# A change to a kernel

A Trainium2 kernel in raw Bass. Each change is traced through the code before it is run; then its result is given, and at the end why.

## The inputs

The reference program's inputs, by name, type and shape:

~~~text
x: float32 [4, 256, 128]
cond_1024: float32 [4, 128]
L0_cond_W_mod: float32 [128, 768]
L0_cond_b_mod: float32 [768]
L0_cond_W_qkv: float32 [128, 3072]
L0_cond_W_out: float32 [1024, 128]
L0_cond_b_out: float32 [128]
L0_cond_W1: float32 [128, 512]
L0_cond_b1: float32 [512]
L0_cond_W2: float32 [512, 128]
L0_cond_b2: float32 [128]
L1_cond_w_norm1: float32 [128]
L1_cond_t1_w1: float32 [128, 128]
L1_cond_t1_b1: float32 [128]
L1_cond_t1_w2: float32 [128, 256]
L1_cond_t1_b2: float32 [256]
L1_cond_w_norm2: float32 [128]
L1_cond_t2_w1: float32 [128, 128]
L1_cond_t2_b1: float32 [128]
L1_cond_t2_w2: float32 [128, 256]
L1_cond_t2_b2: float32 [256]
L1_cond_wq: float32 [128, 128]
L1_cond_bq: float32 [128]
L1_cond_wk: float32 [128, 128]
L1_cond_bk: float32 [128]
L1_cond_wv: float32 [128, 128]
L1_cond_bv: float32 [128]
L1_cond_wo: float32 [128, 128]
L1_cond_bo: float32 [128]
L1_cond_w_gate: float32 [128, 512]
L1_cond_w_up: float32 [128, 512]
L1_cond_w_down: float32 [512, 128]
L2_cond_wi: float32 [128, 128]
L2_cond_ni: float32 [128]
L2_cond_wf: float32 [128, 128]
L2_cond_nf: float32 [128]
L2_cond_wg: float32 [128, 128]
L2_cond_ng: float32 [128]
L2_cond_wo: float32 [128, 128]
L2_cond_no_: float32 [128]
L2_cond_gn: float32 [128]
L2_cond_wm1: float32 [1024, 128]
L2_cond_nm1: float32 [128]
L2_cond_wm2: float32 [128, 512]
L2_cond_nm2: float32 [512]
L2_cond_wa0: float32 [128, 128]
L2_cond_na0: float32 [128]
L2_cond_wa1: float32 [1152, 128]
L2_cond_na1: float32 [128]
L2_cond_wa2: float32 [128, 576]
L2_cond_na2: float32 [576]
L2_cond_wa3: float32 [768, 128]
L2_cond_ba3: float32 [768]
L2_cond_na3: float32 [128]
L2_cond_wr: float32 [768]
L2_cond_wa4: float32 [768, 768]
L2_cond_ba4: float32 [768]
L2_cond_na4: float32 [768]
L3_cond_norm_g: float32 [128]
L3_cond_norm_b: float32 [128]
L3_cond_Wq: float32 [128, 128]
L3_cond_bq: float32 [128]
L3_cond_Wk: float32 [128, 128]
L3_cond_bk: float32 [128]
L3_cond_Wv: float32 [128, 128]
L3_cond_bv: float32 [128]
L3_cond_emb_W: float32 [128, 256]
L3_cond_emb_b: float32 [256]
L3_cond_sn_g: float32 [128]
L3_cond_sn_b: float32 [128]
L3_cond_out_W: float32 [128, 128]
L3_cond_out_b: float32 [128]
~~~

## The kernel

This version passes the check below. Parts that the changes do not touch are left out, as marked.

~~~python
import concourse.bass as bass
import numpy as np
from concourse import mybir
from contextlib import ExitStack
F32 = mybir.dt.float32
BF16 = mybir.dt.bfloat16
F32R = mybir.dt.float32r
ALU = mybir.AluOpType
ACT = mybir.ActivationFunctionType
AX = mybir.AxisListType.X
P = 128
NB, SEQ = 4, 256
QT = SEQ // P
TT_ = NB * QT
TOK = NB * SEQ
H = 16
DH0, DH1 = 64, 8
INNER = H * DH0
FF = 512
ADA = 576
AC = 96
OUT6 = 6 * P
MAGIC = 12582912.0
def columns(sizes):
    at, n = {}, 0
    for name, size in sizes:
        at[name] = (n, n + size)
        n += size
    return at, n
W0, W0N = columns([("mod", 768), ("qkv", 3 * INNER), ("out", INNER), ("w1", FF), ("w2", FF)])
W1, W1N = columns([("t1w1", P), ("t1w2", 2 * P), ("t2w1", P), ("t2w2", 2 * P), ("qkv", 3 * P), ("wo", P),
                   ("gate", FF), ("up", FF), ("down", FF)])
W2, W2N = columns([("wa0", P), ("wa1", 2 * ADA), ("wa3", OUT6), ("wa4", 6 * OUT6), ("wi", P), ("wf", P),
# ... lines 34 to 42 left out
QUANT = [("wa0", P * P), ("wa1", 2 * ADA * P), ("wa2", ADA * P), ("wa3", OUT6 * P), ("wa4", OUT6 * OUT6),
         ("wi", P * P), ("wf", P * P), ("wg", P * P), ("wo", P * P), ("wm1", 2 * FF * P), ("wm2", FF * P)]
QI = {name: n for n, (name, _) in enumerate(QUANT)}
TABLES = [("cos", QT * 2 * DH1), ("sin", QT * 2 * DH1), ("ident", P), ("blocks", P),
          ("sel", NB * P), ("inv_n", 11), ("pick", 4)]
def cond_seq_kernel(nc, x, w0, w1, w2, wa2, w3, col, row, adr, tab, out):
    ctx = ExitStack()
    with ctx:
        sems = {}
        def S(name):
            if name not in sems:
                sems[name] = ctx.enter_context(nc.semaphore(name))
            return sems[name]
        def sb(name, shape, dt=F32):
            return ctx.enter_context(nc.sbuf_tensor(name, shape, dt))
        w0s, w1s, w3s = sb("w0s", [P, W0N]), sb("w1s", [P, W1N]), sb("w3s", [P, W3N])
        w2s = sb("w2s", [P, W2N])
# ... lines 60 to 66 left out
        ones = sb("ones", [P, P])
        halves = sb("halves", [P, 8])
        def part(t, at, name, a=0, b=None):
            s, e = at[name]
            return t[:, s + a:(e if b is None else s + b)]
# ... lines 72 to 87 left out
        def views(area, *named):
            found, n = [], 0
            for shape in named:
                size = int(np.prod(shape))
                v = area[:, n:n + size]
                if len(shape) > 1:
                    names = "abc"[:len(shape)]
                    v = v.rearrange(f"p ({' '.join(names)}) -> p {' '.join(names)}",
                                    **{k: d for k, d in zip(names, shape)})
                found.append(v)
                n += size
            return found
# ... lines 100 to 103 left out
        wsum = sb("wsum", [P, len(QUANT)])
        wpart = sb("wpart", [P, 6])
        wclip = sb("wclip", [P, len(QUANT)])
        wscale = sb("wscale", [P, len(QUANT)])
# ... lines 108 to 114 left out
        with ExitStack() as ctx_area:
# ... lines 116 to 119 left out
            mrow = placed("mrow", [P, 2, SEQ], F32R)
        vtm = vpad[:, 16:].rearrange("p (t h d) -> p t h d", t=TT_, d=32)
        LAYER1_END = 8 * TOK + 16 + TT_ * H * 32 + 4 * P + 2 * SEQ
        AREA = H * SEQ + 8 * SEQ + QT * INNER + 3 * QT * SEQ + 2 * QT * SEQ + QT * INNER + 8 * SEQ
        area = sb("area", [P, AREA])
        areab = area[:, :].bitcast(BF16)
        qk, turned = views(area[:, LAYER1_END:], (2, 2 * P), (2 * P,))
        mcol, = views(w0s[:, TOK:], (2, QT * P))
        mcol = mcol.rearrange("p s (q c) -> p s q c", q=QT)
        qT, kT, vs, pT = views(area[:, :], (2, 8 * SEQ), (2, 8 * SEQ), (2, QT * INNER), (4, QT * SEQ))
        prob, aT = views(big[:, :], (4, QT * SEQ), (8 * SEQ,))
        more, = views(ta.rearrange("p t d -> p (t d)"), (2, QT * SEQ))
        qT, kT = (v.rearrange("p s (c k) -> p s c k", c=8) for v in (qT, kT))
        vs = vs.rearrange("p s (k d) -> p s k d", k=QT)
        pT, prob, more = (v.rearrange("p s (k q) -> p s k q", k=QT) for v in (pT, prob, more))
        prob = [prob[:, n] for n in range(4)] + [more[:, n] for n in range(2)]
        aT = aT.rearrange("p (c q) -> p c q", c=8)
        par, fT, fTm = views(area[:, :], (NB, OUT6), (TOK,), (TT_, P))
        U_AT = NB * OUT6 + TOK + TT_ * P
        u3, = views(area[:, U_AT:], (2, 3 * 4 * P))
        u3 = u3.rearrange("p h (j t d) -> p h j t d", j=3, t=4)
        hidn, = views(area[:, U_AT:], (TT_, FF))
        JUNK_AT = U_AT + TT_ * FF
        junk, qi, qiT, hq, hqT = views(areab[:, 2 * JUNK_AT:], (2, FF), (3, TT_, P), (3, TOK), (QT, FF), (2, 4, P))
        CTX_AT = JUNK_AT + (2 * FF + 2 * 3 * TOK + QT * FF + 2 * 4 * P) // 2
        ctx3, = views(area[:, CTX_AT:], (NB, P))
        NORMS_AT = CTX_AT + NB * P
        dev2, sq, top2, am2, qs = views(area[:, NORMS_AT:], (11, TT_), (11, TT_), (2, 12), (2, 12), (2, 12))
# ... lines 148 to 151 left out
        av = xT[:, :].rearrange("p (s n) -> p s n", s=2)
        qka = big[:, :].rearrange("p (s i t d) -> p s i t d", s=2, i=2, t=QT)
        junk1, = views(tb[:, 4:8, :].rearrange("p t d -> p (t d)").bitcast(BF16), (2, FF))
# ... lines 155 to 160 stand in the diff
        bank = [ctx.enter_context(nc.psum_tensor(f"bank{i}", [P, 512], F32)) for i in range(8)]
        bankb = [b[:, :].bitcast(BF16) for b in bank]
        block = ctx.enter_context(nc.Block())
# ... lines 164 to 169 left out
        DEVIATIONS = {"n1a": (1e-5, P), "n1b": (1e-5, P), "n2a": (1e-6, P), "h2": (1e-8, P), "oo": (1e-5, P),
# ... lines 171 to 174 left out
        NORMS = ["n0a", "n0b", "n1a", "n1b", "n3", "n3y"]
# ... lines 176 to 184 left out
        ADA_SHAPE = {"wa0": (1, P, P), "wa1": (1, P, 2 * ADA), "wa2": (6, AC, P), "wa3": (1, P, OUT6),
                     "wa4": (6, P, OUT6)}
        PAIRS = NB * H // 2
# ... lines 188 to 204 stand in the diff
            at = ch * {"wa0": P, "wa1": 2 * ADA, "wa2": P, "wa3": OUT6, "wa4": OUT6}[name] + lo
            width = P if name == "wa0" else 384
            t, base = (wa2q, 0) if name == "wa2" else (w2q, W2[name][0])
            start = 2 * (base + at // width * width) + at % width
            return t[:, start:start + hi - lo]
        def splits(width):
            return [(lo, min(lo + 384, width)) for lo in range(0, width, 384)]
# ... lines 212 to 243 left out
        def ring_free(entry):
# ... lines 245 to 247 left out
            kind, n, s = RING[k]
            if kind == "AP":
                return "ada_piece", ada_pieces(ADA_NAMES[n]) + s + 1
# ... lines 251 to 259 stand in the diff
            b, j = i // UNITS, i % UNITS
            if j < 4:
                return "a0_qv", 8 * b + j + 1
# ... lines 263 to 273 stand in the diff
            t = qka[:, b % 2, i].rearrange("p t (h r d) -> p (t h) r d", r=4, d=DH1)
            t = t[:, :, low::2, :] if i == 0 else t[:, :, 2 * low:2 * low + 2, :]
            return t.bitcast(dt) if dt is not F32 else t
# ... lines 277 to 281 left out
        def part_place(n):
            b, i, c = n // 4, n // 2 % 2, n % 2
            return (qaT, kaT)[i][:, 2 * c:2 * c + 2, b * SEQ:(b + 1) * SEQ]
# ... lines 285 to 289 left out
        def _(sp):
            sp.dma_start(cols[:, :], col).then_inc(S("col_in"), 16)
            sp.dma_start(xs[:, :, :], x.rearrange("(t p) d -> p t d", p=P)).then_inc(S("x_in"), 16)
            sp.dma_start(part(w0s, W0, "mod"), w0[:, 0:768]).then_inc(S("wmod_in"), 16)
            sp.dma_start(tabs[:, :], tab).then_inc(S("tab_in"), 16)
            for i in range(3):
                lo, hi = 768 + i * INNER, 768 + (i + 1) * INNER
                sp.dma_start(w0s[:, lo:hi], w0[:, lo:hi]).then_inc(S(("wq0_in", "wk0_in", "wv0_in")[i]), 16)
            sp.dma_start(rows[:, :], row[0, :].partition_broadcast(P)).then_inc(S("row_in"), 16)
            sp.dma_start(w0s[:, 768 + 3 * INNER:W0N], w0[:, 768 + 3 * INNER:W0N]).then_inc(S("w0_in"), 16)
            sp.dma_start(w1s[:, :], w1).then_inc(S("w1_in"), 16)
            sp.dma_start(w3s[:, :], w3).then_inc(S("w3_in"), 16)
            sp.dma_start(w2s[:, :], w2).then_inc(S("w2_in"), 16)
            sp.dma_start(wa2s[:, :], wa2).then_inc(S("w2_in"), 16)
            sp.dma_start(adrs[:, :], adr).then_inc(S("adr_in"), 16)
            for half in range(2):
                sp.wait_ge(S("result"), half + 1)
# ... lines 307 to 310 left out
        def _(pool):
            pool.memset(halves[:, :], -0.5).then_inc(S("const"), 1)
            pool.memset(ones[:, :], 1.0).then_inc(S("const"), 1)
            pool.memset(magic[:, 0:1], MAGIC).then_inc(S("magic"), 1)
            pool.memset(magic[:, 1:2], -MAGIC).then_inc(S("magic"), 1)
# ... lines 316 to 318 left out
            def normalised(p):
                pool.wait_ge(S("a0_rec"), p + 1)
                for n in (2 * p, 2 * p + 1):
                    pool.tensor_tensor(prob[n % SLOTS], prob[n % SLOTS],
                                       rrec0[:, n % 4, :].unsqueeze(2).to_broadcast([P, QT, SEQ]), ALU.mult
                                       ).then_inc(S("a0_nrm"), 1)
            def batch_rstd(b):
                pool.wait_ge(S("a0_variance"), b + 1)
# ... lines 327 to 333 stand in the diff
            pool.memset(vpad[:, :], 0.0).then_inc(S("v_zero"), 1)
# ... lines 335 to 340 stand in the diff
                    r = dev2[:, n, 4 * half:4 * half + 4]
                    if tag in STATS:
                        pool.wait_ge(S("stats"), nth(STATS, tag, half))
                        pool.tensor_scalar(r, mv[:, 4 * half:4 * half + 4, 1], eps, None, ALU.add
                                           ).then_inc(S("variance"), 1)
                    else:
                        pool.wait_ge(S("squared"), nth(SQUARED, tag, half))
                        pool.tensor_scalar(r, sq[:, n, 4 * half:4 * half + 4], 1.0 / width, eps, ALU.mult,
# ... lines 349 to 355 stand in the diff
                src, dst = part(w2s, W2, name), part(l2q, L2Q, name)
                pool.tensor_scalar(src, src, wscale[:, j:j + 1], MAGIC, ALU.mult, ALU.add).then_inc(S("wq_step"), 1)
                pool.wait_ge(S("wq_step"), steps[0] + 1)
                pool.tensor_scalar(src, src, MAGIC, 1.0, ALU.subtract, ALU.min).then_inc(S("wq_step"), 1)
                pool.wait_ge(S("wq_step"), steps[0] + 2)
                steps[0] += 2
                pool.tensor_scalar(dst, src, -1.0, None, ALU.max).then_inc(S("l2q"), 1)
            BEHIND = {"wa0": ("wi", "wf"), "wa1": ("wg", "wo"), "wa2": ("wm1",), "wa3": ("wm2",)}
            pool.wait_ge(S("x_ready"), 2)
            for c, (name, width) in enumerate(ADA_DEVIATIONS.items()):
                pool.wait_ge(S("ada_square"), c + 1)
                pool.tensor_scalar(a4s[:, 2:3], a4s[:, 2:3], 1.0 / width, 1e-6 if name == "wr" else 1e-8, ALU.mult,
# ... lines 368 to 372 left out
            deviation("n1b")
            for tag in list(DEVIATIONS)[2:]:
                if tag != "hh":
                    deviation(tag)
                else:
                    for t in range(TT_):
                        pool.wait_ge(S("m2_h"), t + 1)
                        pool.tensor_tensor(hidn[:, t, :], big[:, t * FF:(t + 1) * FF], part(rows, ROW, "nm2"),
                                           ALU.mult).then_inc(S("m2_hn"), 1)
# ... lines 382 to 384 left out
        def _(act):
            def acti(o, i, f, **kw):
                return nc.scalar.activation(o, i, f, **kw)
            act.wait_ge(S("col_in"), 16)
            acti(silu_c[:, :], part(cols, COL, "c"), ACT.Silu).then_inc(S("silu_c"), 1)
# ... lines 390 to 394 left out
            def squares(tag, half, src, into):
# ... lines 396 to 398 left out
                for t in half_of(half):
                    m = acti(into[:, half, (t % 4) * P:(t % 4 + 1) * P], src(t), ACT.Square,
# ... lines 401 to 405 left out
            def take_unit(i):
                b, j = i // UNITS, i % UNITS
                act.wait_ge(S("a0_unit"), i + 1)
                src = bank[unit_bank(i)][:, :]
                if j < 4:
                    acti(qT[:, b % 2, 2 * j:2 * j + 2, :], src.rearrange("p (c q) -> p c q", c=2), ACT.Copy,
                         scale=float(DH0) ** -0.5).then_inc(S("a0_qv"), 1)
                elif j >= 8:
                    u = j - 8
                    acti(vs[:, b % 2, u // 2, u % 2 * 512:(u % 2 + 1) * 512], src, ACT.Copy).then_inc(S("a0_qv"), 1)
            def exponents(n):
                act.wait_ge(S("a0_max"), n + 1)
                if n >= SLOTS:
                    act.wait_ge(S("a0_T"), n - SLOTS + 1)
                for q in range(QT):
# ... lines 421 to 432 stand in the diff
                src = wa2s[:, lo:lo + n] if name == "wa2" else part(w2s, W2, name, lo, lo + n)
                if u == 0:
                    act.wait_ge(S("magic"), 2)
                    act.wait_ge(S("wscale"), 1)
                if u >= 2:
                    act.wait_ge(S("wq"), u - 1)
                acti(rounded_at[u % 2][0:r, 0:n], src, ACT.Identity, scale=wscale[0:r, j:j + 1], bias=magic[0:r, 0:1]
                     ).then_inc(S("wq_round"), 1)
            def signs(u):
                name, lo, n = PIECES[u]
                r = AC if name == "wa2" else P
                act.wait_ge(S("wq_round"), u + 1)
                acti((wa2q if name == "wa2" else w2q)[:, 2 * (lo + (0 if name == "wa2" else W2[name][0])):][:, 0:n],
# ... lines 446 to 469 stand in the diff
                     bias=part(cols, COL, ("t1b1", "t2b1")[i])).then_inc(S("hid1"), 1)
            for half in range(2):
                modulated("n0b", half, lambda b: mod0[:, 4, b:b + 1], lambda b: mod0[:, 3, b:b + 1])
            for u in range(8):
                act.wait_ge(S("m0_hmm"), u + 1)
                j, half = u % 4, u // 4
                acti(big[:, j * TOK + half * 512:j * TOK + half * 512 + 512], bank[u][:, :], ACT.Gelu,
                     bias=part(cols, COL, "b1", j, j + 1)).then_inc(S("m0_h"), 1)
            act.wait_ge(S("x_ready"), 1)
            squares("n1a", 0, lambda t: xs[:, t, :], junk1)
            act.wait_ge(S("ada_cols"), 1)
            modulated("n1a", 0, lambda b: ada1[:, 0, b:b + 1], lambda b: ada1[:, 1, b:b + 1])
            act.wait_ge(S("x_ready"), 2)
            squares("n1a", 1, lambda t: xs[:, t, :], junk1)
            modulated("n1a", 1, lambda b: ada1[:, 0, b:b + 1], lambda b: ada1[:, 1, b:b + 1])
            def high_parts(b):
                for i, x_ in enumerate((ta, tb)):
                    if b >= 2:
                        act.wait_ge(S("a1_part"), 4 * (b - 2) + 2 * (i + 1))
                    acti(hi_of(b, i), x_[:, b * QT:(b + 1) * QT, :].rearrange("p t (h d) -> p (t h) d", d=DH1)
                         .unsqueeze(2).to_broadcast([P, QT * H, 2, DH1]), ACT.Copy).then_inc(S("a1_hi"), 1)
# ... lines 491 to 500 left out
            acti(SRC["wa0"], SRC["wa0"], ACT.Silu).then_inc(S("silu_row"), 1)
            def ada_square(name):
                n, width = list(ADA_DEVIATIONS).index(name), ADA_DEVIATIONS[name]
                acti(a4[:, 1, 0:width], SRC[name], ACT.Square, accum_out=a4s[:, 2:3]).then_inc(S("ada_square"), 1)
            def ada_result(name, s):
                act.wait_ge(S("ada_worth"), ADA_NAMES.index(name) + 1)
                lo, hi = splits(ADA_SHAPE[name][2])[s]
# ... lines 508 to 511 left out
            def weave(i):
                if i == WEAVE["wa2"] - 1:
                    act.wait_ge(S("ada_piece"), ada_pieces("wa2"))
                    acti(a4[:, 0, 0:ADA], a4[:, 2, 0:ADA], ACT.Silu).then_inc(S("silu_row"), 1)
# ... lines 516 to 531 left out
            def take_outputs(half):
                act.wait_ge(S("a1_aTmm"), half + 1)
                acti(aT1[half], (bank[6] if half else ring_bank("T", 0, 0))[:, :], ACT.Copy).then_inc(S("a1_aT"), 1)
# ... lines 535 to 537 left out
            def take_maxima(c):
# ... lines 539 to 541 left out
                acti(mrow[:, c % 2, :], ring_bank("M", c, 0)[:, 0:SEQ], ACT.Copy).then_inc(S("a1_M"), 1)
# ... lines 543 to 548 left out
            def take_values(b):
# ... lines 550 to 552 left out
                acti(av[:, b % 2, :], bank[7][:, :], ACT.Copy).then_inc(S("a1_av"), 1)
# ... lines 554 to 581 left out
            def turned(k):
                name, half = WHOLE[k]
                act.wait_ge(S("whole_T"), k + 1)
                acti(qiT[:, PLACE[name], half * 512:half * 512 + 512], bankb[6 + k % 2][:, 0:512],
                     ACT.Copy).then_inc(S("whole_Ts"), 1)
# ... lines 587 to 602 left out
            def forgets_T(half):
                act.wait_ge(S("h2_fT"), half + 1)
                acti(fT[:, half * 512:half * 512 + 512], bank[half][:, :], ACT.Copy).then_inc(S("h2_fTs"), 1)
# ... lines 606 to 641 left out
            def hidden_turned(t):
                act.wait_ge(S("m2_hqT"), t + 1)
                acti(hqT[:, t % 2, :, :], bankb[t % 2][:, 0:512], ACT.Copy).then_inc(S("m2_hqTs"), 1)
# ... lines 645 to 669 left out
            def exp_queries(half):
                act.wait_ge(S("l3_qsub"), half + 1)
                h4 = slice(4 * half, 4 * half + 4)
                acti(ta[:, h4, :], ta[:, h4, :], ACT.Exp).then_inc(S("l3_qexp"), 1)
            exp_queries(0)
            for half in range(2):
                act.wait_ge(S("l3_kT"), half + 1)
                acti(tb[:, 4 * half:4 * half + 4, :], two(half), ACT.Copy).then_inc(S("l3_kt"), 1)
            exp_queries(1)
            for half in range(2):
                act.wait_ge(S("l3_qT"), half + 1)
                acti(xT[:, half * 512:half * 512 + 512], bank[3 + half][:, :], ACT.Copy).then_inc(S("l3_q"), 1)
                act.wait_ge(S("l3_y"), half + 1)
                acti(ta[:, 4 * half:4 * half + 4, :], two(half), ACT.Copy).then_inc(S("l3_ys"), 1)
# ... lines 684 to 686 left out
        def _(pe):
            mm = nc.tensor.matmul
# ... lines 689 to 691 left out
            for j in range(6):
                m = mm(bank[0][:, 4 * j:4 * j + 4], part(w0s, W0, "mod", j * P, (j + 1) * P), silu_c[:, :],
# ... lines 694 to 696 left out
            for b in range(NB):
                for g in range(2):
                    o = (b % 2) * 2 * P + g * P
                    m = mm(bank[1 + b // 2][:, o:o + P], silu_rep[:, b, :],
                           part(w0s, W0, "mod", (3 * g + 2) * P, (3 * g + 3) * P), start=True, stop=True)
# ... lines 702 to 711 left out
            def unit(i):
                b, j = i // UNITS, i % UNITS
                if i < 8:
                    pe.wait_ge(S("xT"), (1, 1, 2, 4)[i % 4])
                else:
# ... lines 717 to 724 stand in the diff
                    for cc in range(2):
                        at = (j // 4) * INNER + (2 * (j % 4) + cc) * P
                        m = mm(to[:, cc * SEQ:(cc + 1) * SEQ], part(w0s, W0, "qkv", at, at + P), rhs,
                               start=True, stop=True)
                else:
                    pe.wait_ge(S("wv0_in"), 16)
                    u = j - 8
                    m = mm(to[:, :], xT[:, b * SEQ + u // 2 * P:b * SEQ + (u // 2 + 1) * P],
                           part(w0s, W0, "qkv", 2 * INNER + u % 2 * 512, 2 * INNER + (u % 2 + 1) * 512),
                           start=True, stop=True)
                m.then_inc(S("a0_unit"), 1)
            def pair_scores(p):
                b, c = p // 8, p % 8
                pe.wait_ge(S("a0_qv"), 8 * b + c // 2 + 1)
                pe.wait_ge(S("a0_k"), 4 * b + c // 2 + 1)
                if p >= 2:
                    pe.wait_ge(S("a0_exp"), 2 * p - 2)
                for q in range(QT):
                    for a in range(2):
                        r = slice(a * DH0, (a + 1) * DH0)
                        m = mm(bank[(2 * p + a) % 4][:, q * SEQ:(q + 1) * SEQ], qT[r, b % 2, c, q * P:(q + 1) * P],
                               kT[r, b % 2, c, :], start=True, stop=True)
                        if q == QT - 1:
                            m.then_inc(S("a0_S"), 1)
            def turn0(n):
                pe.wait_ge(S("a0_nrm"), n + 1)
                if n < 4:
                    pe.wait_ge(S("a0_k"), 4)
                if n >= 2:
                    pe.wait_ge(S("a0_pT"), n - 1)
                for k in range(QT):
                    for q in range(QT):
                        m = nc.tensor.transpose(bank[4 + n % 2][:, k * SEQ + q * P:k * SEQ + (q + 1) * P],
# ... lines 758 to 811 stand in the diff
                       start=True, stop=True)
            m.then_inc(S("t_mm"), 1)
            pe.wait_ge(S("hid1"), 2)
            for i in range(2):
                for half in range(2):
                    m = mm(bank[4][:, 8 * i + 4 * half:8 * i + 4 * half + 4],
# ... lines 818 to 820 left out
            for half in range(2):
                m = mm(bank[4][:, 16 + 4 * half:20 + 4 * half], part(w3s, W3, "emb", half * P, (half + 1) * P),
                       silu_c[:, :], start=True, stop=True)
            m.then_inc(S("cond_mm"), 1)
            pe.wait_ge(S("a0_y"), NB)
            normed_T("n0b", 0)
            normed_T("n0b", 1)
            def down_half(tag, w, at, name, half, to, ready):
                pe.wait_ge(S(ready[0]), ready[1])
                for t in half_of(half):
                    for j in range(4):
                        m = mm(two(to)[:, t % 4, :], big[:, j * TOK + t * P:j * TOK + (t + 1) * P],
# ... lines 833 to 857 left out
            for n in range(4 * NB):
# ... lines 859 to 862 left out
                for g in range(2):
                    for t in range(QT):
                        m = nc.tensor.transpose(bank[6 + n % 2][:, g * SEQ + t * P:g * SEQ + (t + 1) * P],
# ... lines 866 to 868 left out
            def ring_enter(*entry):
                before = ring_free(entry)
                if before:
                    pe.wait_ge(S(before[0]), before[1])
# ... lines 873 to 879 left out
                                            ident[0:NB, 0:NB])
                m.then_inc(S("ada_qT"), 1)
# ... lines 882 to 888 stand in the diff
                    m = mm(to[0:NB, 0:hi - lo], a4T[0:r, ch, :], ada_weight(name, ch, lo, hi),
                           start=(ch == 0), stop=(ch == n - 1))
# ... lines 891 to 904 left out
            def outputs(half):
                pe.wait_ge(S("a1_aT"), half + 1)
                to = bank[5] if half else ring_enter("O", 0, 0)
                for t in half_of(half):
                    m = mm(to[:, (t % 4) * P:(t % 4 + 1) * P], aT1[half][:, (t % 4) * P:(t % 4 + 1) * P],
# ... lines 910 to 1135 left out
        def _(dve):
# ... lines 1137 to 1156 left out
            def wait_dev(tag, half):
                dve.wait_ge(S("deviation"), nth(DEVIATIONS, tag, half))
# ... lines 1159 to 1201 left out
            def worths(tag, half, at, n, weight, step):
# ... lines 1203 to 1210 left out
                V.scalar_tensor_tensor(a, a, 1.0 / 127.0, wclip[:, QI[weight]:QI[weight] + n].unsqueeze(2)
                                       .to_broadcast([P, n, 4]), ALU.mult, ALU.mult).then_inc(S("l2_scale"), 1)
# ... lines 1213 to 1260 left out
                V.tensor_reduce(nmax[:, c % 2, :, h % 8], ring_bank("S", n, 0)[:, :].rearrange("p (q k) -> p q k", q=QT),
                                AX, ALU.max, negate=True).then_inc(S("a1_max"), 1)
            def maxima(c):
# ... lines 1264 to 1266 left out
                src = nmax[:, c % 2].rearrange("p q (g r) -> p q r g", r=4)
# ... lines 1268 to 1272 left out
                link(V.tensor_copy(column(0).bitcast(F32R), src))
                tt(column(1), src, column(0), ALU.subtract).then_inc(S("a1_hl"), 1)
            def normalise(b):
# ... lines 1276 to 1278 left out
                src = ring_bank("F", b, 0)[:, :].rearrange("p (q h e) -> p q h e", q=QT, e=16)
                link(V.reciprocal(rrec[:, :, :], src[:, :, :, DH1]))
                tt(att1[:, b * QT:(b + 1) * QT, :].rearrange("p q (h d) -> p q h d", d=DH1), src[:, :, :, 0:DH1],
                   rrec[:, :, :].unsqueeze(3).to_broadcast([P, QT, H, DH1])).then_inc(S("a1_norm"), 1)
            def take_keys(i):
                b, j = i // UNITS, i % UNITS
                if 4 <= j < 8:
                    dve.wait_ge(S("a0_unit"), i + 1)
                    V.tensor_copy(kT[:, b % 2, 2 * (j - 4):2 * (j - 4) + 2, :].rearrange("p c k -> p (c k)"),
                                  bank[unit_bank(i)][:, :]).then_inc(S("a0_k"), 1)
            def top0(n):
                dve.wait_ge(S("a0_S"), n + 1)
                V.tensor_reduce(nmax0[:, n % 4, :], bank[n % 4][:, :].rearrange("p (q k) -> p q k", q=QT), AX,
                                ALU.max, negate=True).then_inc(S("a0_max"), 1)
# ... lines 1293 to 1299 stand in the diff
                if p >= 2:
# ... lines 1301 to 1310 stand in the diff
                link(tt(xb, xb, yb[:, :, :], ALU.add))
                for q in range(QT):
                    m = V.bn_stats(bns[:, q, :], xs[:, b * QT + q, :])
                link(m)
                for q in range(QT):
                    m = V.bn_aggr(mv[:, q, :], bns[:, q, :])
                link(m)
                ts(rstd[:, 0:QT], mv[:, 0:QT, 1], 1e-5, None, ALU.add).then_inc(S("a0_variance"), 1)
            def batch_normed(b):
                dve.wait_ge(S("a0_rstd"), b + 1)
                for q in range(QT):
                    t = b * QT + q
                    m = ts(xn[:, t, :], xs[:, t, :], mv[:, q, 0:1], rstd[:, q:q + 1], ALU.subtract, ALU.mult)
                m.then_inc(S("a0_normed"), 1)
            def weight_sum(k):
                name = SUMS[k]
                if k == 0:
                    dve.wait_ge(S("w2_in"), 32)
                if name == "wa4":
                    after(sums_made[0])
                    V.tensor_reduce(wsum[:, QI[name]:QI[name] + 1], wpart[:, :], AX, ALU.add).then_inc(S("wsum"), 1)
                elif name.startswith("wa4_"):
                    ch = int(name[4:])
                    m = V.tensor_reduce(wpart[:, ch:ch + 1], part(w2s, W2, "wa4", ch * OUT6, (ch + 1) * OUT6), AX,
                                        ALU.add, apply_absolute_value=True)
                    if ch == 5:
                        sums_made[0] = mark(m)
                elif name == "wi":
                    V.tensor_reduce(wsum[:, QI["wi"]:QI["wo"] + 1],
                                    part(w2s, W2, "wi", 0, 4 * P).rearrange("p (w d) -> p w d", d=P), AX, ALU.add,
                                    apply_absolute_value=True)
                else:
                    r, src = (AC, wa2s[:, :]) if name == "wa2" else (P, part(w2s, W2, name))
                    V.tensor_reduce(wsum[0:r, QI[name]:QI[name] + 1], src, AX, ALU.add, apply_absolute_value=True)
            sums_made = [0]
            scales_made = [0]
            def weight_scales(k):
                if k == 0:
                    dve.wait_ge(S("wsum_out"), 1)
                    scales_made[0] = mark(tt(wclip[:, :], wclip[:, :], part(tabs, TAB, "inv_n")))
                elif k == 1:
                    after(scales_made[0])
                    scales_made[0] = mark(ts(wclip[:, :], wclip[:, :], 1e-5, None, ALU.max))
# ... lines 1354 to 1392 stand in the diff
            dve.wait_ge(S("cond_mm"), 1)
            link(tt(ada1[:, 0:2, :], bank[4][:, 0:8].rearrange("p (j b) -> p j b", b=NB),
                    part(cols, COL, "t1b2").unsqueeze(2).to_broadcast([P, 2, NB]), ALU.add))
            link(tt(ada1[:, 2:4, :], bank[4][:, 8:16].rearrange("p (j b) -> p j b", b=NB),
                    part(cols, COL, "t2b2").unsqueeze(2).to_broadcast([P, 2, NB]), ALU.add))
            for i, w in ((0, "wn1"), (2, "wn2")):
                link(ts(ada1[:, i, :], ada1[:, i, :], 1.0, part(cols, COL, w), ALU.add, ALU.mult))
# ... lines 1400 to 1402 left out
            link(V.scalar_tensor_tensor(emb3[:, 1, :], emb3[:, 0, :], part(cols, COL, "snb"), emb3[:, 1, :],
                                        ALU.mult, ALU.add))
            ts(emb3[:, 0, :], emb3[:, 0, :], part(cols, COL, "sng"), None, ALU.mult).then_inc(S("ada_cols"), 1)
# ... lines 1406 to 1414 left out
            rms_norm("n1a", 0)
# ... lines 1416 to 1456 left out
            def weave(i):
                for n, name in enumerate(ADA_NAMES):
# ... lines 1459 to 1465 left out
                    if s == USE:
# ... lines 1467 to 1469 left out
                        V.scalar_tensor_tensor(row, SRC[name], a4s[:, 2:3], part(adrs, ADR, "na" + name[2]),
                                               ALU.mult, ALU.mult).then_inc(S("ada_row"), 1)
# ... lines 1472 to 1478 left out
                    if s == SCALE:
                        dve.wait_ge(S("ada_worth"), n + 1)
                        ts(row, row, a4s[:, 4:5], MAGIC, ALU.mult, ALU.add).then_inc(S("ada_row"), 1)
                    if s == CLIP:
                        dve.wait_ge(S("ada_row"), 3 * n + 2)
                        ts(row, row, MAGIC + 127.0, MAGIC - 128.0, ALU.min, ALU.max).then_inc(S("ada_row"), 1)
                    if s == TAKE:
                        dve.wait_ge(S("ada_qT"), n + 1)
                        ts(a4T[0:r, 0:chs, :], ring_bank("AT", n, 0)[0:r, 0:4 * chs].rearrange("p (c b) -> p c b", b=NB), MAGIC, None,
                           ALU.subtract).then_inc(S("ada_qTs"), 1)
# ... lines 1489 to 1497 left out
                if i == WEAVE["wr"] + USE:
                    dve.wait_ge(S("ada_rstd"), 5)
                    V.scalar_tensor_tensor(SRC["wa4"], SRC["wr"], a4s[:, 2:3], part(adrs, ADR, "wr"), ALU.mult,
                                           ALU.mult).then_inc(S("ada_src"), 1)
                    dve.wait_ge(S("ada_src"), 3)
            def attention_out(half):
                dve.wait_ge(S("a1_ymm"), half + 1)
                h4 = slice(4 * half, 4 * half + 4)
                src = (bank[5] if half else ring_bank("O", 0, 0))[:, :].rearrange("p (t d) -> p t d", d=P)
# ... lines 1507 to 1564 left out
            for half in range(2):
# ... lines 1566 to 1571 left out
                for b in (2 * half, 2 * half + 1):
                    V.tensor_tensor_scan(xT[:, b * SEQ:(b + 1) * SEQ], fT[:, b * SEQ:(b + 1) * SEQ],
                                         bank[2 + half][:, (b % 2) * SEQ:(b % 2 + 1) * SEQ], 0.0,
                                         ALU.mult, ALU.add).then_inc(S("h2_scan"), 1)
# ... lines 1576 to 1607 left out
            def hidden(t):
                dve.wait_ge(S("m2_silu"), t + 1)
                hid = big[:, t * FF:(t + 1) * FF]
                V.scalar_tensor_tensor(hid, bank[2 * (t % 2) + 3][:, :], am2[:, t // 4, 0, t % 4:t % 4 + 1], hid,
                                       ALU.mult, ALU.mult).then_inc(S("m2_h"), 1)
            def hidden_whole(t):
# ... lines 1614 to 1623 left out
                ts(hq[:, t % 2, :], o, MAGIC, MAGIC, ALU.add, ALU.subtract).then_inc(S("m2_hq"), 1)
# ... lines 1625 to 1662 left out
            for half in range(2):
                hs = heads_of(half)
                for t in half_of(half):
                    dve.wait_ge(S("l3_qv"), t // 2 * 2 + 2)
                    src = bank[2 + t // 2][:, (t % 2) * 2 * P:(t % 2 + 1) * 2 * P]
# ... lines 1668 to 1672 left out
                tt(qh[:, hs, :], qh[:, hs, :], by_head(qmx[:, hs]), ALU.subtract).then_inc(S("l3_qsub"), 1)
            for half in range(2):
# ... lines 1675 to 1682 left out
                for b in (2 * half, 2 * half + 1):
                    V.scalar_tensor_tensor(ctx3[:, b, :], two(2 + 3 * half)[:, b, :], ks[:, b:b + 1], part(tabs, TAB, "blocks"),
                                           ALU.mult, ALU.mult).then_inc(S("l3_ctx"), 1)
# ... lines 1686 to 1691 left out
            for half in range(2):
# ... lines 1693 to 1696 left out
                tt(ta[:, h4, :], ta[:, h4, :], xs[:, h4, :], ALU.add).then_inc(S("result"), 1)
def shape_tables():
    at, n = columns(TABLES)
# ... lines 1700 to 1756 left out
~~~

## The check

Each version is built for the chip and then run in the instruction-level simulator with its race detector on. The run must end, and the outputs must be finite and agree with the reference within bounds. A version can fail by a data race, a semaphore race, a deadlock, NaN or inf, wrong values, a read of memory that it has not written, or a refusal by the build. The simulator fills memory that was never written with NaN and refuses most reads of bytes that still belong to an earlier tile.

## Change 1, to the kernel above

~~~diff
--- before.py
+++ after.py
@@ -155,6 +155,7 @@
         aT1 = [tab_[:, 4 * n:4 * n + 4, :].rearrange("p t d -> p (t d)") for n in range(2)]
         a4 = w0s[0:NB, TOK + 512:TOK + 512 + 3 * 2 * ADA].rearrange("p (a n) -> p a n", a=3)
         params = adrs[:, 0:OUT6]
+        piece = part(w0s, W0, "mod", 0, 3 * P)
         w2q, wa2q = w2s[:, :].bitcast(BF16), wa2s[:, :].bitcast(BF16)
         l2q = w0s[:, :].bitcast(BF16)
         rounded_at = [tb[:, 3 * n:3 * n + 3, :].rearrange("p t d -> p (t d)") for n in range(2)]
@@ -188,17 +189,17 @@
         PIECES = [("wa0", 0, P)] + [(name, lo, 384) for name, width in
                                     (("wa1", 2 * ADA), ("wa2", 6 * P), ("wa3", OUT6), ("wa4", 6 * OUT6))
                                     for lo in range(0, width, 384)]
-        SUM_STEP = 5
+        SUM_STEP = 2
         SUMS = ["wa0", "wa1", "wa2", "wa3", "wa4_0", "wa4_1", "wa4_2", "wa4_3", "wa4_4", "wa4_5", "wi", "wm1", "wm2",
                 "wa4"]
-        TOTAL_STEP = SUM_STEP + len(SUMS) // 2
-        DOUBLE = 6
+        TOTAL_STEP = SUM_STEP + (len(SUMS) + 2) // 3
+        QUADS = PAIRS // 2
+        QUANT_STEP = TOTAL_STEP + 1
+        ACT_PIECES = 10
         L2Q, _ = columns([(name, dict(QUANT)[name] // P) for name in ("wi", "wf", "wg", "wo", "wm1", "wm2")])
-        def pieces_of(s):
-            k = s - TOTAL_STEP - 2
-            if k < 0:
-                return []
-            return [u for u in ([2 * k, 2 * k + 1] if k < DOUBLE else [k + DOUBLE]) if u < len(PIECES)]
+        def piece_of(d):
+            u = d - QUANT_STEP
+            return u if 0 <= u < ACT_PIECES else None
         def pieces_to(name):
             return max(u for u, (n, _, _) in enumerate(PIECES) if n == name) + 1
         def ada_weight(name, ch, lo, hi):
@@ -251,9 +252,8 @@
             return {"S": ("a1_max", n + 1), "M": ("a1_M", n + 1), "F": ("a1_norm", n + 1), "T": ("a1_aT", n + 1),
                     "O": ("x_ready", 3 + n), "AT": ("ada_qTs", n + 1)}[kind]
         UNITS = 12
-        UNIT_STEP = [(0, 1), (2, 3), (4, 5), (), (6, 7), (8, 9), (10,), (11,)]
         SLOTS = 6
-        TURN_LAG, VALUE_LAG = 2, 3
+        VALUE_LAG = 2
         def unit_bank(i):
             return 4 + i % 4 if i < 8 else 7
         def unit_taken(i):
@@ -263,11 +263,10 @@
             if j < 8:
                 return "a0_k", 4 * b + j - 3
             return "a0_qv", 8 * b + j - 3
-        def step_units(s):
-            b, j = s // 8 + 1, s % 8
-            if s < 8:
-                return [8 + 2 * s, 9 + 2 * s]
-            return [b * UNITS + u for u in UNIT_STEP[j]] if b < NB else []
+        def step_units(d):
+            return [i for i in range(8 + 3 * d, 11 + 3 * d) if i < NB * UNITS]
+        AFTER_RESULT = {26: 1, 38: 2}
+        AFTER_TOTAL = 8 + 3 * TOTAL_STEP
         def ada_pieces(name):
             return sum(len(splits(ADA_SHAPE[n][2])) for n in ADA_NAMES[:ADA_NAMES.index(name)])
         def parts_of(b, i, low, dt):
@@ -327,7 +326,7 @@
                 pool.tensor_tensor(rstd[:, 0:QT], rstd[:, 0:QT], halves[:, 0:QT], ALU.pow).then_inc(S("a0_rstd"), 1)
             for p in range(PAIRS):
                 normalised(p)
-                if p % 8 == 2 and p > 8:
+                if p % 8 == 5 and p > 8:
                     batch_rstd(p // 8 - 1)
             batch_rstd(NB - 1)
             pool.wait_ge(S("a0_normed"), NB)
@@ -335,6 +334,24 @@
             pool.memset(mcol[:, :, :, :], 0.0).then_inc(S("m_zero"), 1)
             pool.wait_ge(S("v_zero"), 1)
             pool.memset(vtm[:, :, :, DH1:DH1 + 1], 1.0).then_inc(S("v_zero"), 1)
+            def pool_piece(u):
+                name, lo, n = PIECES[u]
+                j, k = QI[name], 2 * (u - ACT_PIECES)
+                src = part(w2s, W2, name, lo, lo + n)
+                if k == 0:
+                    pool.wait_ge(S("wscale"), 1)
+                else:
+                    pool.wait_ge(S("wq_pool"), u - ACT_PIECES)
+                pool.tensor_scalar(piece[:, 0:n], src, wscale[:, j:j + 1], MAGIC, ALU.mult, ALU.add
+                                   ).then_inc(S("wp_step"), 1)
+                pool.wait_ge(S("wp_step"), k + 1)
+                pool.tensor_scalar(piece[:, 0:n], piece[:, 0:n], MAGIC, 1.0, ALU.subtract, ALU.min
+                                   ).then_inc(S("wp_step"), 1)
+                pool.wait_ge(S("wp_step"), k + 2)
+                pool.tensor_scalar(w2q[:, 2 * (W2[name][0] + lo):][:, 0:n], piece[:, 0:n], -1.0, None, ALU.max
+                                   ).then_inc(S("wq_pool"), 1)
+            for u in range(ACT_PIECES, ACT_PIECES + 4):
+                pool_piece(u)
             def deviation(tag, which=(0, 1)):
                 n, (eps, width) = dev_index(tag), DEVIATIONS[tag]
                 for half in which:
@@ -349,7 +366,11 @@
                                            ALU.add).then_inc(S("variance"), 1)
                     pool.wait_ge(S("variance"), nth(DEVIATIONS, tag, half))
                     pool.tensor_tensor(r, r, halves[:, 0:4], ALU.pow).then_inc(S("deviation"), 1)
-            deviation("n1a")
+            deviation("n1a", (0,))
+            pool_piece(ACT_PIECES + 4)
+            deviation("n1a", (1,))
+            for u in range(ACT_PIECES + 5, len(PIECES)):
+                pool_piece(u)
             steps = [0]
             def whole_weights(name):
                 j = QI[name]
@@ -421,12 +442,11 @@
                     e = acti(prob[n % SLOTS][:, q, :], bank[n % 4][:, q * SEQ:(q + 1) * SEQ], ACT.Exp,
                              bias=nmax0[:, n % 4, q:q + 1], accum_out=rsum0[:, n % 4, q:q + 1])
                 e.then_inc(S("a0_exp"), 1)
-            def take_outputs0(p):
-                act.wait_ge(S("a0_PV"), p + 1)
-                if p == TOTAL_STEP - VALUE_LAG:
-                    act.wait_ge(S("wsum_mm"), 1)
-                    acti(wclip[:, :], bank[6][:, SEQ:SEQ + len(QUANT)], ACT.Copy).then_inc(S("wsum_out"), 1)
-                acti(aT[:, p % 8, :], bank[6][:, 0:SEQ], ACT.Copy).then_inc(S("a0_aT"), 1)
+            def take_outputs0(e):
+                act.wait_ge(S("a0_PV"), e + 1)
+                c = 2 * (e % 4)
+                acti(aT[:, c:c + 2, :], bank[6][:, :].rearrange("p (c q) -> p c q", c=2), ACT.Copy
+                     ).then_inc(S("a0_aT"), 1)
             def rounds(u):
                 name, lo, n = PIECES[u]
                 j, r = QI[name], AC if name == "wa2" else P
@@ -446,24 +466,32 @@
                      rounded_at[u % 2][0:r, 0:n], ACT.Sign, bias=magic[0:r, 1:2]).then_inc(S("wq"), 1)
             for u in range(4):
                 take_unit(u)
-            for s in range(PAIRS + VALUE_LAG):
-                units = step_units(s)
+            for d in range(QUADS + VALUE_LAG):
+                units, u = step_units(d), piece_of(d)
+                if d == TOTAL_STEP:
+                    act.wait_ge(S("wsum_mm"), 1)
+                    acti(wclip[:, :], bank[7][:, 0:len(QUANT)], ACT.Copy).then_inc(S("wsum_out"), 1)
+                if d < QUADS:
+                    exponents(4 * d)
+                    exponents(4 * d + 1)
+                if u is not None and d >= QUADS:
+                    rounds(u)
+                if d >= VALUE_LAG:
+                    take_outputs0(d - VALUE_LAG)
                 for i in units[0:1]:
                     take_unit(i)
-                if s < PAIRS:
-                    exponents(2 * s)
-                for u in pieces_of(s):
-                    rounds(u)
+                if d < QUADS:
+                    exponents(4 * d + 2)
                 for i in units[1:2]:
                     take_unit(i)
-                if s < PAIRS:
-                    exponents(2 * s + 1)
-                for u in pieces_of(s):
-                    signs(u)
+                if u is not None and d < QUADS:
+                    rounds(u)
+                if d < QUADS:
+                    exponents(4 * d + 3)
                 for i in units[2:]:
                     take_unit(i)
-                if s >= VALUE_LAG:
-                    take_outputs0(s - VALUE_LAG)
+                if u is not None:
+                    signs(u)
             act.wait_ge(S("t_mm"), 1)
             for i in range(2):
                 acti(hid1[:, i, :], bank[3][:, 4 * i:4 * i + 4], ACT.Silu,
@@ -717,8 +745,10 @@
                     pe.wait_ge(S("xT"), b + 1)
                 if i >= 4:
                     pe.wait_ge(S(unit_taken(i - 4 if i < 8 else i - 1)[0]), unit_taken(i - 4 if i < 8 else i - 1)[1])
-                if j == 6 and b >= 2:
-                    pe.wait_ge(S("a0_y"), b - 1)
+                if i in AFTER_RESULT:
+                    pe.wait_ge(S("a0_y"), AFTER_RESULT[i])
+                if i == AFTER_TOTAL:
+                    pe.wait_ge(S("wsum_out"), 1)
                 to, rhs = bank[unit_bank(i)], xT[:, b * SEQ:(b + 1) * SEQ]
                 if j < 8:
                     pe.wait_ge(S("wq0_in" if j < 4 else "wk0_in"), 16)
@@ -758,54 +788,66 @@
                                                 prob[n % SLOTS][:, q, k * P:(k + 1) * P], ident)
                 m.then_inc(S("a0_T"), 1)
             def pair_values(p):
-                b, c = p // 8, p % 8
+                b, c, at = p // 8, p % 8, p % 2 * SEQ
                 pe.wait_ge(S("a0_pT"), 2 * p + 2)
                 pe.wait_ge(S("a0_qv"), 8 * b + 8)
-                if p >= 1:
-                    pe.wait_ge(S("a0_aT"), p)
+                if p >= 2:
+                    pe.wait_ge(S("a0_aT"), p // 2)
                 for k in range(QT):
                     for a in range(2):
-                        m = mm(bank[6][a * DH0:(a + 1) * DH0, 0:SEQ],
+                        m = mm(bank[6][a * DH0:(a + 1) * DH0, at:at + SEQ],
                                vs[:, b % 2, k, c * P + a * DH0:c * P + (a + 1) * DH0],
                                pT[:, (2 * p + a) % 4, k, :], start=(k == 0), stop=(k == QT - 1))
-                m.then_inc(S("a0_PV"), 1)
-                if p == TOTAL_STEP - VALUE_LAG:
-                    pe.wait_ge(S("wsum"), 1)
-                    mm(bank[6][:, SEQ:SEQ + len(QUANT)], ones[:, :], wsum[:, :], start=True, stop=True
-                       ).then_inc(S("wsum_mm"), 1)
-            def result(b):
-                pe.wait_ge(S("w0_in"), 16)
-                pe.wait_ge(S("a0_aT"), 8 * b + 8)
-                if b:
-                    pe.wait_ge(S("a0_y"), b)
-                before = min((b + 2) * UNITS + 5, NB * UNITS - 1)
-                pe.wait_ge(S(unit_taken(before)[0]), unit_taken(before)[1])
+                if p % 2:
+                    m.then_inc(S("a0_PV"), 1)
+            def weight_total():
+                pe.wait_ge(S(unit_taken(AFTER_TOTAL - 1)[0]), unit_taken(AFTER_TOTAL - 1)[1])
+                pe.wait_ge(S("wsum"), 1)
+                mm(bank[7][:, 0:len(QUANT)], ones[:, :], wsum[:, :], start=True, stop=True).then_inc(S("wsum_mm"), 1)
+            def result(b, chunks_=range(8)):
+                pe.wait_ge(S("a0_aT"), 4 * b + (chunks_[-1] + 1) // 2)
+                if chunks_[0] == 0:
+                    pe.wait_ge(S("w0_in"), 16)
+                    before = min(8 + 3 * (4 * b + 5) + 2, NB * UNITS - 1)
+                    pe.wait_ge(S(unit_taken(before)[0]), unit_taken(before)[1])
+                    if b:
+                        pe.wait_ge(S("a0_y"), b)
                 for q in range(QT):
-                    for c in range(8):
+                    for c in chunks_:
                         m = mm(bank[7][:, q * P:(q + 1) * P], aT[:, c, q * P:(q + 1) * P],
-                               part(w0s, W0, "out", c * P, (c + 1) * P), start=(c == 0), stop=(c == 7))
-                m.then_inc(S("a0_ymm"), 1)
+                               part(w0s, W0, "out", c * P, (c + 1) * P), start=(c == 0 and q == 0), stop=(c == 7),
+                               skip_group_check=True)
+                if chunks_[-1] == 7:
+                    m.then_inc(S("a0_ymm"), 1)
             for i in range(8):
                 unit(i)
-            for s in range(PAIRS + VALUE_LAG + 1):
-                units = step_units(s)
-                turned_pair = s - TURN_LAG if TURN_LAG <= s < PAIRS + TURN_LAG else None
-                if s < PAIRS:
-                    pair_scores(s)
+            for d in range(QUADS + VALUE_LAG):
+                units = step_units(d)
+                if d < QUADS:
+                    pair_scores(2 * d)
+                    pair_scores(2 * d + 1)
+                if d == TOTAL_STEP:
+                    weight_total()
+                if d >= VALUE_LAG:
+                    pair_values(2 * (d - VALUE_LAG))
+                    pair_values(2 * (d - VALUE_LAG) + 1)
                 for i in units[0:1]:
                     unit(i)
-                if turned_pair is not None:
-                    turn0(2 * turned_pair)
+                if 1 <= d <= QUADS:
+                    turn0(4 * d - 4)
+                    turn0(4 * d - 3)
                 for i in units[1:2]:
                     unit(i)
-                if turned_pair is not None:
-                    turn0(2 * turned_pair + 1)
+                if 1 <= d <= QUADS:
+                    turn0(4 * d - 2)
+                    turn0(4 * d - 1)
                 for i in units[2:]:
                     unit(i)
-                if s % 8 == VALUE_LAG and s > 8:
-                    result(s // 8 - 1)
-                if VALUE_LAG <= s < PAIRS + VALUE_LAG:
-                    pair_values(s - VALUE_LAG)
+                if d % 4 == 1 and 5 <= d < QUADS:
+                    result(d // 4 - 1)
+                if d == QUADS:
+                    result(NB - 1, range(6))
+            result(NB - 1, range(6, 8))
             pe.wait_ge(S("w1_in"), 16)
             for i in range(2):
                 m = mm(bank[3][:, 4 * i:4 * i + 4], part(w1s, W1, ("t1w1", "t2w1")[i]), part(cols, COL, "c"),
@@ -882,7 +924,9 @@
             def ada_product(name, s):
                 n, r, width = ADA_SHAPE[name]
                 pe.wait_ge(S("ada_qTs"), ADA_NAMES.index(name) + 1)
-                pe.wait_ge(S("wq"), pieces_to(name))
+                pe.wait_ge(S("wq"), min(pieces_to(name), ACT_PIECES))
+                if pieces_to(name) > ACT_PIECES:
+                    pe.wait_ge(S("wq_pool"), pieces_to(name) - ACT_PIECES)
                 lo, hi = splits(width)[s]
                 to = ring_enter("AP", ADA_NAMES.index(name), s)
                 for ch in range(n):
@@ -1293,7 +1337,7 @@
             def take0(n):
                 dve.wait_ge(S("a0_T"), n + 1)
                 if n >= 4:
-                    dve.wait_ge(S("a0_PV"), n // 2 - 1)
+                    dve.wait_ge(S("a0_PV"), n // 4)
                 V.tensor_copy(pT[:, n % 4].rearrange("p k q -> p (k q)"), bank[4 + n % 2][:, :]).then_inc(S("a0_pT"), 1)
             def worth0(p):
                 dve.wait_ge(S("a0_exp"), 2 * p + 2)
@@ -1301,10 +1345,11 @@
                     dve.wait_ge(S("a0_nrm"), 2 * p - 2)
                 at = 2 * p % 4
                 V.reciprocal(rrec0[:, at:at + 2, :], rsum0[:, at:at + 2, :]).then_inc(S("a0_rec"), 1)
-            def batch_out(b):
+            def batch_taken(b):
                 dve.wait_ge(S("a0_ymm"), b + 1)
                 tt(yb[:, :, :], bank[7][:, 0:QT * P].rearrange("p (q d) -> p q d", q=QT),
                    row_bc(part(rows, ROW, "b_out"), QT), ALU.add).then_inc(S("a0_y"), 1)
+            def batch_out(b):
                 dve.wait_ge(S("a0_y"), b + 1)
                 link(tt(yb[:, :, :], yb[:, :, :], row_bc(gates[:, b, 0, :], QT)))
                 xb = xs[:, b * QT:(b + 1) * QT, :]
@@ -1354,39 +1399,44 @@
                 else:
                     after(scales_made[0])
                     V.reciprocal(wscale[:, :], wclip[:, :]).then_inc(S("wscale"), 1)
-            def prepared(s, at):
-                if SUM_STEP <= s < TOTAL_STEP and at < 2:
-                    weight_sum(2 * (s - SUM_STEP) + at)
-                if s == TOTAL_STEP + 1:
+            def prepared(d, at):
+                if SUM_STEP <= d < TOTAL_STEP and 3 * (d - SUM_STEP) + at < len(SUMS):
+                    weight_sum(3 * (d - SUM_STEP) + at)
+                if d == TOTAL_STEP:
                     weight_scales(at)
             for i in range(4, 8):
                 take_keys(i)
-            for s in range(PAIRS + VALUE_LAG + 1):
-                units = step_units(s)
-                turned_pair = s - TURN_LAG if TURN_LAG <= s < PAIRS + TURN_LAG else None
-                if s < PAIRS:
-                    top0(2 * s)
-                if 1 <= s <= PAIRS:
-                    worth0(s - 1)
-                prepared(s, 0)
+            for d in range(QUADS + VALUE_LAG):
+                units = step_units(d)
+                if 1 <= d <= QUADS:
+                    worth0(2 * d - 1)
+                if d < QUADS:
+                    for n in range(4 * d, 4 * d + 4):
+                        top0(n)
+                if d % 4 == 3 and d > 4:
+                    batch_normed(d // 4 - 1)
                 for i in units[0:1]:
                     take_keys(i)
-                if s < PAIRS:
-                    top0(2 * s + 1)
-                if turned_pair is not None:
-                    take0(2 * turned_pair)
-                prepared(s, 1)
+                if d < QUADS:
+                    worth0(2 * d)
+                prepared(d, 0)
+                if 1 <= d <= QUADS:
+                    take0(4 * d - 4)
+                    take0(4 * d - 3)
+                prepared(d, 1)
                 for i in units[1:2]:
                     take_keys(i)
-                if turned_pair is not None:
-                    take0(2 * turned_pair + 1)
-                prepared(s, 2)
+                if 1 <= d <= QUADS:
+                    take0(4 * d - 2)
+                    take0(4 * d - 1)
                 for i in units[2:]:
                     take_keys(i)
-                if s % 8 == VALUE_LAG and s > 8:
-                    batch_out(s // 8 - 1)
-                if s % 8 == VALUE_LAG + 1 and s > 8:
-                    batch_normed(s // 8 - 1)
+                if d % 4 == 2 and d > 4:
+                    batch_out(d // 4 - 1)
+                prepared(d, 2)
+                if d % 4 == 1 and d > 4:
+                    batch_taken(d // 4 - 1)
+            batch_out(NB - 1)
             batch_normed(NB - 1)
             dve.wait_ge(S("a0_normed"), NB)
             dve.sem_inc(S("normed"), 2)
~~~

### Trace

1. Hunks in order.
- `piece` names w0s columns 0..383.
- Constants: SUM_STEP, TOTAL_STEP, QUADS, QUANT_STEP, ACT_PIECES, `piece_of`.
- `step_units` gives three units a step; AFTER_RESULT and AFTER_TOTAL are added.
- Pool: `batch_rstd` moves to p%8==5; `pool_piece` is new (wp_step, wq_pool, w2q); n1a is split in halves.
- ACT: `take_outputs0` takes 512 columns of bank 6; wclip now comes from bank 7; new loop.
- PE: new waits in `unit`; `pair_values` uses two halves of bank 6; `weight_total` and a split `result` use bank 7; new loop.
- `ada_product` waits on wq and wq_pool.
- DVE: `take0` wait, `batch_taken`, `prepared`, new loop.

2. Constants. PAIRS=32, QUADS=16, len(SUMS)=14, TOTAL_STEP=2+16//3=7, QUANT_STEP=8, AFTER_TOTAL=29. PIECES has 1+3+2+2+12=20 entries. ACT takes u=0..9 at d=8..17, and the loop ends at d=17. Pool takes 14..19 after 10..13, so both sets are complete. Units: d=0 gives 8,9,10; d=13 gives only 47. All 48 run.

3. Are units early enough? Batch 1 q/k units are 12..19, finished at d=3; pair 8 is scored at d=4. Batch 2 ends q/k at 31 (d=7) for pair 16 at d=8. Batch 3 ends at 43 (d=11) for d=12. Values need `a0_qv >= 8*b+8`: unit 11 at d=1 for d=2, 23 at d=5 for d=6, 35 at d=9 for d=10, 47 at d=13 for d=14. No wait points forward.

4. Do they overwrite live slots of qT, kT, vs? Unit 24 (d=5) rewrites qT slot 0, last read by pair 7 at d=3. Unit 32 (d=8) rewrites vs slot 0, last read by `pair_values(7)` at d=5. Unit 44 (d=12) rewrites vs slot 1, last read at d=9. Each copy waits on `a0_unit`, a later matmul; the Trainium skill's TensorE page says matmuls complete in program order. Closed.

5. Bank 7, the riskiest sharing. Each unit from 8 on waits `unit_taken(i - 1)`. At d=5, units 23,24,25 precede `result(0)`, whose before is 8+15+2=25. Unit 26 waits a0_y 1. At d=9 before=37 and unit 38 waits a0_y 2. At d=13 before is min(49,47)=47, with no later unit. `result(3)` waits a0_y 3. At d=7 `weight_total` waits `unit_taken(28)`, and unit 29 waits wsum_out, incremented by the ACT copy out of bank 7. No two engines meet there.

6. Accumulation in `result`: `start=(c == 0 and q == 0)`. Does q=1, c=0 add onto old unit values? The PSUM page of the Trainium skill says the first matmul's flag clears bits over the whole bank in the quadrants written; M is 128, so all four. q=1, c=0 therefore finds clear bits and overwrites. In the split `result(3)`, range(6) sets both halves and range(6,8) adds with start false. Only `pair_values`, on bank 6, lies between. The values come out right. `skip_group_check=True` covers the unusual group form; whether the builder has that argument is not printed.

7. Bank 6. `at = p % 2 * SEQ`; pair 1 starts at column 256 and clears bits, but pair 0's group is finished and its data stays. For a=0/1 the outputs are partitions 0..63 and 64..127, different quadrants. p=2 waits a0_aT 1, p=30 waits 15, and p=31 also 15. ACT waits `a0_PV, e + 1`; the increment occurs at odd p, 16 in all. The rearranged [P,2,256] view matches `aT[:, c:c+2, :]`.

8. aT reuse. `take_outputs0(4)` writes chunks 0,1 at d=6 after a0_PV 5, whose matmul follows `result(0)` on PE. `result(0)` waits 4 takes; the split waits 15, then 16. `a0_ymm` gets one increment a batch, four in all, because only ranges ending in 7 count. Closed.

9. pT reuse: `take0(n)` waits `n // 4`. n=4 overwrites tile 0, read by pair 0 in e=0, so count 1 is right. n=6 needs pair 1, also e=0. n=63 waits 15, covering e=14, pairs 28 and 29; tile 59 belongs to pair 29. Right.

10. Softmax scratch. Exponent 4d+2 rewrites rsum0 of pair 2d-1; DVE runs `worth0(2 * d - 1)` before the top0 calls that release it. Exponent 4d rewrites pair 2d-2, whose worth0 ran at step d-1. rrec0 keeps its a0_nrm wait. nmax0 slot n%4 is rewritten after a0_S, which waits `a0_exp 2p-2`, covering exponent n-4.

11. Cycles inside a step? PE d=7: scores 14 and 15 need a0_exp 26 and 28, all from d≤6. `weight_total` needs take_keys(28) and wsum, both DVE d=6 (SUMS index 13 is at=1). ACT then copies; DVE waits wsum_out at `prepared(7,0)` after its top0s. Exponent 4d+3 needs a0_T 4d-2, that is turn0(4d-3), placed before the second unit on PE. Its a0_nrm needs worth0(2d-2), from step d-1. turn0(4d-2) needs worth0(2d-1), the head of DVE's step. Pair values need a0_pT 4d-4, all from step d-1. No cycle.

12. Norm chain. Pool's `batch_rstd(0)` follows normalised(13), which needs worth0(13), at the head of DVE d=7, before `batch_normed(0)`. The variance comes from `batch_out(0)` at d=6. The same holds at p=21/d=11 and p=29/d=15. Batch 3 is taken at d=17 after PE's tail result, then out and normed after the loop. yb is rewritten at d=9 only after batch_out(0) at d=6. Closed.

13. Weight sums: d=2..6 cover indices 0..13 once. wa4_5 is index 9 (d=5), before "wa4". `weight_scales` 0,1,2 run at d=7 in order, and ACT's first `rounds` waits wscale at d=8.

14. `pool_piece`. Are columns 0..383 of w0s still read? The mod matmuls precede wsum_mm on PE, and Pool waits wscale, which follows it. mcol and a4 start at 1024 or above; l2q spans 2048 bf16, or 1024 words, and is written by Pool later. Views in left-out lines cannot be checked. Step waits are exact: k=0 waits 1, 2; k=18 waits 19, 20; the next piece waits wq_pool. The bf16 output overlays the front of its own source, already consumed. Subtract, min 1, max -1 yields the sign of the rounded value, as ACT gives. SBUF only, so GpSimd's lack of PSUM access does not matter here.

15. `ada_product`: wa3 ends at piece 8, so wq 8 suffices; wa4 ends at 20, so wq 10 plus wq_pool 10. Both are reached. Pool's n1a halves still run in order, and its pieces wait on nothing after wscale and its own steps.

16. No fault was found. The riskiest access is the second half of `result` in bank 7 without a start flag, closed by the bank-wide clear at c=0, q=0 and by a0_y 3. Residual risk lies in the hidden aliases of w0s and in the builder's group argument. The forecast is a pass.

Verdict before the run: it passes the check (chance of passing: 86 in 100).

### Result

The version passed the check. It also gave the right result on a Trainium2 chip.

## Why change 1 passed

A near version failed with a data race:

~~~text
RaceCondition: Single-core race (core 0)
WRITE(area) without proper synchronization with prior op WRITE(area) which is Pool instruction #91, but this WRITE is only synchronized with Pool instructions through #78.
Prior Instruction I-208 :  PL TensorScalarPtr wait:S[wq_pool]>=3 out=[dt.float32@area_set+14336:[[14848, 128], [1, 384]]] in=[dt.float32@w2s_set+3968:[[8704, 128], [1, 384]], dt.float32@wscale_set+4:[[11, 128], [1, 1]], 12582912] op0=AluOpType.mult reverse0=False op1=AluOpType.add reverse1=False apply_transpose=False is_tensor_scalar_addr=False is_scalar_tensor_tensor=False is_tensor_tensor_scan=False negate_second_output=False  update:S[wp_step]++1
[cut]
~~~

From that version to this one:

~~~diff
--- before.py
+++ after.py
@@ -127,5 +127,5 @@
         mcol, = views(w0s[:, TOK:], (2, QT * P))
         mcol = mcol.rearrange("p s (q c) -> p s q c", q=QT)
-        qT, kT, vs, pT, piece = views(area[:, :], (2, 8 * SEQ), (2, 8 * SEQ), (2, QT * INNER), (4, QT * SEQ), (3 * P,))
+        qT, kT, vs, pT = views(area[:, :], (2, 8 * SEQ), (2, 8 * SEQ), (2, QT * INNER), (4, QT * SEQ))
         prob, aT = views(big[:, :], (4, QT * SEQ), (8 * SEQ,))
         more, = views(ta.rearrange("p t d -> p (t d)"), (2, QT * SEQ))
@@ -156,4 +156,5 @@
         a4 = w0s[0:NB, TOK + 512:TOK + 512 + 3 * 2 * ADA].rearrange("p (a n) -> p a n", a=3)
         params = adrs[:, 0:OUT6]
+        piece = part(w0s, W0, "mod", 0, 3 * P)
         w2q, wa2q = w2s[:, :].bitcast(BF16), wa2s[:, :].bitcast(BF16)
         l2q = w0s[:, :].bitcast(BF16)
~~~

The easiest place to break is where `piece`, the new Pool scratch, lives. Here it is `piece = part(w0s, W0, "mod", 0, 3 * P)`, w0s columns 0 to 383. The printed readers of those columns are PE's mod matmuls. They precede `weight_total` on PE; `wsum_mm`, `wsum_out` and `wscale` then lead to Pool's `pool.wait_ge(S("wscale"), 1)`. `mcol` starts at column 1024 and `a4` at 1536, and the overlapping `l2q` is written later by Pool itself.

The near version put `piece` in `area` after `pT`: 4096 + 4096 + 4096 + 2048 = 14336, the offset in the message. `NORMS_AT` is also 14336 (13824 + 4 * 128), so `piece` covered `dev2`, `sq` and the views after them. The prior write waits `wq_pool` >= 3 and reads w2s at 3968 = 2048 + 1920: piece 13, first operation. Another write to `area` was ordered with Pool only through #78, while this one is #91. That write is cut from the message; likely it is an n1a statistic going into `sq` from another engine, which waits for nothing from the pieces.

The deciding rule, behind the message, is that two writes to the same bytes from different engines need proper synchronization, such as a semaphore chain. Moving the scratch to w0s removes the overlap.

The trace in hindsight. The forecast was right. Step 14 decided it: it asked who still reads w0s columns 0..383 and closed that with the `wscale` chain, and it bounded `mcol`, `a4` and `l2q`. Steps 5 and 6 closed the bank 7 sharing, and their counts 25, 37 and 47 recount correctly. Step 14 left hidden views of w0s open, and step 6 left the group argument open; the build and the clean simulator run settle both for the checker, and the chip run gave the right result. Step 16 ranked bank 7 as the riskiest access, while the near run shows the place of `piece` to be a live risk too.

To carry over. When a change adds a scratch view over a shared buffer, compute its column range and compare it with every later view of that buffer, including those of the next phase. Then name the semaphore chain from the old readers to the scratch, and from the scratch to the next writer on another engine.
